# A change to a kernel

A Trainium2 kernel in raw Bass. Each change is traced through the code before it is run; then its result is given, and at the end why.

## The inputs

From the reference program:

~~~python
kernel_name = 'mk_vit_tower_cls_d1_tok_img768_r4_6610c6'
~~~

The reference program's inputs, by name, type and shape:

~~~text
x: float32 [128, 224, 224, 3]
cls_tok: float32 [1, 1, 192]
L0_tok_gamma: float32 [3840]
L0_tok_beta: float32 [3840]
L0_tok_W: float32 [3840, 192]
L0_tok_b: float32 [192]
L0_attn_w_in: float32 [192, 768]
L0_attn_b_in: float32 [768]
L0_attn_w_filt: float32 [64, 192]
L0_attn_b_filt: float32 [192]
L0_attn_w_short: float32 [192, 1, 3]
L0_attn_b_short: float32 [192]
L0_attn_w_out: float32 [192, 192]
L0_attn_b_out: float32 [192]
L0_ffn_weights_in: float32 [21, 192]
L0_ffn_weights_out: float32 [21, 192]
~~~

## The kernel

This version passes the check below. Parts that the changes do not touch are left out, as marked.

~~~python
import numpy as np
import concourse.bass as bass
from concourse import mybir
F32 = mybir.dt.float32
F32R = mybir.dt.float32r
ALU = mybir.AluOpType
ACT = mybir.ActivationFunctionType
AXIS = mybir.AxisListType
NIMG, IMG, CH, PATCH, DIM = 128, 224, 3, 16, 192
GRID = IMG // PATCH
NTOK = GRID * GRID + 1
QUAD = 4
NBATCH = -(-NTOK // QUAD)
PTOK = NBATCH * QUAD
HALF = DIM // 2
# ... lines 16 to 23 left out
NCHUNK = 8
COPY_POOL = (3, 8, 13)
# ... lines 26 to 32 stand in the diff
TAP1L = PTOK - TAP0
HANK = TAP0 + NTOK
GPADW = 424
CG = 8
# ... lines 37 to 42 stand in the diff
COPY_GAP = 1200
# ... lines 44 to 56 left out
def build(nc, x, cls_tok, gamma, beta, W, tok_b, w_in, b_in, w_filt, b_filt, w_short, b_short,
          w_out, b_out, wn_in, wn_out, c_basis, c_count, out):
    def dram(name, shape):
        return nc.dram_tensor(name, shape, F32, kind="Internal").ap()
# ... lines 61 to 67 stand in the diff
        def __init__(self, start):
            self.at = start
        def take(self, name, shape, dt=F32):
            size = 4 * int(np.prod(shape[1:]))
            t = nc.alloc_sbuf_tensor_at(name, shape, dt, offset=self.at)
            self.at += -(-size // 32) * 32
            return t
    base = -(-nc.sbuf_base // 32) * 32
# ... lines 76 to 82 stand in the diff
    taps_b = fixed.take("taps_b", [HALF, 2])
    half_neg = fixed.take("half_neg", [128, 16])
# ... lines 85 to 92 left out
    htile = [r1.take(f"htile{s}", [128, GRID, HCOL]) for s in range(2)]
# ... lines 94 to 107 left out
    bn6 = r1.take("bn6", [128, GRID, 6])
    hvar = r1.take("hvar", [128, GRID])
# ... lines 110 to 126 left out
    node_m = pr2.take("node_mean", [NODEX, 1])
    cls_h = pr2.take("cls_h", [128, HCOL])
# ... lines 129 to 137 stand in the diff
    xn_hi = [r2.take(f"xn_hi{s}", [HALF + 1, 2, QUAD * 128], F32R) for s in range(2)]
# ... lines 139 to 147 stand in the diff
    src0 = [r3.take(f"src0_{s}", [TAP0, CG, 128]) for s in range(2)]
# ... lines 149 to 161 stand in the diff
    rstd4 = [r4.take(f"rstd4_{s}", [128, QUAD]) for s in range(2)]
    logit = r4.take("logit", [128, QUAD, NODEX])
    gel = r4.take("gel", [128, QUAD, NODEX])
    branch = r4.take("branch", [128, QUAD, INNER, 2])
    visit = r4.take("visit", [128, QUAD, NODEX])
    act = r4.take("act", [128, QUAD, NODEX])
    coef = r4.take("coef", [128, QUAD, NODEX])
    tail = r4.take("tail", [128, QUAD])
    coefT = r4.take("coefT", [128, 128])
    assert max(r1.at, r2.at, r3.at, r4.at) <= nc.sbuf_usable_end, (r1.at, r2.at, r3.at, r4.at)
    assert pr.at <= big + 8 * BAND * PITCH and pr2.at <= prep_end, (pr.at, pr2.at, prep_end)
    ps = nc.alloc_psum_tensor("psum", [128, 8, 512], F32)
    S = nc.alloc_semaphore
    BIAS_STEP = 13
# ... lines 176 to 182 stand in the diff
    pads_stored, cls_stored = S("pads_stored"), S("cls_stored")
# ... lines 184 to 190 left out
    h_stored = [S(f"h_stored{s}") for s in range(2)]
# ... lines 192 to 204 stand in the diff
    taps_loaded = [S(f"taps_loaded{s}") for s in range(2)]
# ... lines 206 to 216 stand in the diff
    out_stored = [S(f"out_stored{s}") for s in range(2)]
    def wait(eng, sem, value):
        if not isinstance(value, int) or value > 0:
            eng.wait_ge(sem, value)
    def hold(eng, sem, value):
        if not isinstance(value, int) or value > 0:
            eng.wait_ge(sem, value)
            if not isinstance(value, int):
                eng.sem_inc(carried, 1)
# ... lines 226 to 229 left out
        for hh in range(3):
# ... lines 231 to 269 left out
    def rep(row, n):
        return bass.AP(tensor=row.tensor, offset=row.offset, ap=[[0, n]] + [list(a) for a in row.ap])
    with nc.Block() as block:
        @block.sync
        def _(sp):
# ... lines 275 to 304 left out
            sp.dma_start(short_scr[:, :, PTOK, :], zeros[0:HALF, 0:256].rearrange("p (h b) -> p h b", h=2))\
# ... lines 306 to 313 stand in the diff
                sp.dma_start(node_out[NODEX * q:NODEX * q + NODES, q, :], wn_out).then_inc(small_loaded, 16)
                sp.dma_start(node_out[NODEX * q + NODES:NODEX * (q + 1), q, :],
# ... lines 316 to 350 left out
            sp.wait_ge(pads_stored, 32)
# ... lines 352 to 359 stand in the diff
            def step2(i, s, turn, on):
                if on(0) and on(-1):
                    wait(sp, xn_ready, i)
                    load_hin(i + 1, 1 - s)
                if on(1):
# ... lines 365 to 368 left out
                    for hf in range(2):
                        sp.wait_ge(proj_ready, 2 * b + hf + 1)
# ... lines 371 to 376 stand in the diff
                n = NBATCH // 2
# ... lines 378 to 389 left out
            with sp.Fori(0, NGROUP // 2 - 1) as j:
                for s in range(2):
                    g = 2 * j + s
# ... lines 393 to 415 stand in the diff
        @block.gpsimd
        def _(pool):
            nc.gpsimd.memset(ident[:, :], 0.0).then_inc(ident_set, 1)
            nc.gpsimd.memset(wf[:, :, :], 0.0).then_inc(prep_pool, 1)
            pool.wait_ge(ident_set, 1)
            nc.gpsimd.affine_select(out=ident[:, :], in_=ident[:, :], compare_op=ALU.not_equal, fill=1.0,
# ... lines 422 to 428 stand in the diff
            nc.gpsimd.memset(band[1][:, :, 0:LEAD], 0.0)
# ... lines 430 to 433 left out
            def rsqrt_tokens(hh, s):
                pool.wait_ge(tvar_ready, hh + 1)
                nc.gpsimd.tensor_tensor(trstd[s][:, :], tvar[:, :], half_neg[:, 0:GRID], ALU.pow).then_inc(trstd_ready, 1)
# ... lines 437 to 444 stand in the diff
                    rsqrt_tokens(hh - 1, 1 - s)
                hold(pool, band_loaded[s], 16 * (turn + 1))
# ... lines 447 to 465 left out
# ... lines 466 to 476 stand in the diff
        @block.scalar
        def _(act_e):
# ... lines 479 to 510 left out
            def copy_token(n, s, ww, hh, first):
                act_e.wait_ge(tok_in_psum, n + 1)
                if ww == 0 and not first:
                    wait(act_e, h_ready, hh - 1)
                nc.scalar.activation(praw[s][:, ww, :], ps[:, 4 + ww % 2, 0:WCOL], ACT.Copy).then_inc(tok_copied, 1)
# ... lines 516 to 521 stand in the diff
                if on(0):
                    for hf in range(2):
# ... lines 524 to 528 left out
                        nc.scalar.activation(xnT[s][:, hf, 2:2 + QUAD, :], ps[0:HALF, hf, :], ACT.Copy).then_inc(xnT_ready, 1)
                    for hf in range(2):
# ... lines 531 to 537 stand in the diff
                        if hf == 0:
                            wait(act_e, short_stored[s], 16 * turn)
                        nc.scalar.activation(short[s][:, hf, :], xnT[s][:, hf, 1:1 + QUAD, :], ACT.Identity,
                                             bias=taps_b[:, hf:hf + 1], scale=taps[:, hf, 1:2]).then_inc(centre_ready, 1)
# ... lines 542 to 555 stand in the diff
                for s in range(2):
# ... lines 557 to 559 left out
                    dst = Y[:, 0:NTOK, bass.ds(CG * g, 4)].rearrange("p l (k c) -> p l k c", k=2)
                    nc.scalar.activation(dst, v, ACT.Copy).then_inc(conv_kept_act, 1)
# ... lines 562 to 582 stand in the diff
            count = [0]
            def own(ins):
                count[0] += 1
                ins.then_inc(dve_step, 1)
                dve.wait_ge(dve_step, count[0])
# ... lines 588 to 596 left out
            own(nc.vector.tensor_reduce(node_m[:, :], nodes[:, :], AXIS.X, ALU.add))
# ... lines 598 to 605 stand in the diff
                own(nc.vector.tensor_copy(filt_p[:, hf, SPAD:SPAD + NTOK], ps[0:HALF, hf, 0:NTOK]))
# ... lines 607 to 667 left out
            def finish(hh, s, ww):
# ... lines 669 to 691 left out
                for w in FINISH[1][ww]:
                    dve.wait_ge(h_made, GRID * hh + w + 1)
                    nc.vector.bn_stats(bn6[:, w, :], htile[s][:, w, 0:DIM]).then_inc(bn_made, 1)
# ... lines 695 to 701 stand in the diff
                return hh // 2 if isinstance(hh, int) else turn_of[0]
# ... lines 703 to 706 left out
            def tile_outer(hh, s, turn, first, last):
                turn_of[0] = turn if s == 1 else turn - 1
# ... lines 709 to 714 stand in the diff
                                        ALU.subtract).then_inc(win_split, 1)
            def norm(i, s, turn):
                dve.wait_ge(hin_loaded[s], 16 * (turn + 1))
                if not (isinstance(i, int) and i < 2):
# ... lines 719 to 725 stand in the diff
            def step2(i, s, turn, on):
                if on(0):
                    if on(-1):
                        norm(i + 1, 1 - s, turn + (1 if s == 1 else 0))
                    for hf in range(2):
# ... lines 731 to 737 stand in the diff
# ... lines 738 to 740 left out
                    for hf in range(2):
                        dve.wait_ge(left_ready, 2 * i + hf + 1)
                        nc.vector.scalar_tensor_tensor(short[s][:, hf, :], xnT[s][:, hf, 2:2 + QUAD, :].rearrange("p l b -> p (l b)"),
                                                       taps[:, hf, 2:3], short[s][:, hf, :], ALU.mult, ALU.add).then_inc(short_ready, 1)
                if on(1):
# ... lines 746 to 764 stand in the diff
                    dve.wait_ge(conv_in_psum, 2 * g + 2)
                    v = ps[:, 4 * s + 2:4 * s + 4, 0:2 * NTOK].rearrange("p k (c l) -> p l k c", c=2)[:, ::-1, :, :]
# ... lines 767 to 848 stand in the diff
            pe.wait_ge(ident_set, 2)
            pe.wait_ge(tables_loaded, 16 * 7)
            pe.wait_ge(dve_step, 3)
            for hf in range(2):
                nc.tensor.matmul(ps[0:HALF, hf, 0:NTOK], filt_w[:, hf * HALF:(hf + 1) * HALF], filt_b[:, :], start=True, stop=True)
                last = nc.tensor.transpose(ps[0:HALF, 2 + hf, 0:NODEX], nodes[:, hf * HALF:(hf + 1) * HALF], ident[0:NODEX, 0:NODEX])
# ... lines 855 to 904 left out
            def split3(o, lhs, rhs, hf_list=(0, 1)):
                for hf in hf_list:
                    (ah, al), (bh, bl) = lhs(hf), rhs(hf)
                    nc.tensor.matmul(o, ah, bh, start=(hf == 0), stop=False)
                    nc.tensor.matmul(o, ah, bl, start=False, stop=False)
                    last = nc.tensor.matmul(o, al, bh, start=False, stop=(hf == 1))
                return last
            def step2(i, s, turn, on):
# ... lines 913 to 923 left out
                if on(1):
                    b, p = i - 1, 1 - s
                    def tok(q):
                        return lambda hf: (xn_hi[p][0:K[hf], hf, 128 * q:128 * q + 128], xn_lo[p][0:K[hf], hf, 128 * q:128 * q + 128])
# ... lines 928 to 940 stand in the diff
# ... lines 941 to 943 left out
                                last = split3(ps[0:HALF, mh, :],
# ... lines 945 to 950 left out
            def convolve(g, s, turn, first):
                pe.wait_ge(taps_loaded[s], 48 * (turn + 1))
                for c in range(CG):
# ... lines 954 to 959 left out
# ... lines 960 to 1024 stand in the diff
# ... lines 1025 to 1037 left out
~~~

## The check

Each version is built for the chip and then run in the instruction-level simulator with its race detector on. The run must end, and the outputs must be finite and agree with the reference within bounds. A version can fail by a data race, a semaphore race, a deadlock, NaN or inf, wrong values, a read of memory that it has not written, or a refusal by the build. The simulator fills memory that was never written with NaN and refuses most reads of bytes that still belong to an earlier tile.

## Change 1, to the kernel above

~~~diff
--- before.py
+++ after.py
@@ -26,7 +26,7 @@
 PATCH_SLOT = [2 if w in COPY_POOL else (w - sum(v < w for v in COPY_POOL)) % 2 for w in range(GRID)]
 WCOL = DIM + 2
 KROW = NFEAT // 128
-HCOL = DIM + 2
+HCOL = DIM + 3
 SPAD = NTOK // 2
 TAP0 = 112
 TAP1 = NTOK - TAP0
@@ -37,6 +37,7 @@
 NGROUP = DIM // CG
 FFREQ = 64
 NODES, NODEX = 21, 32
+DIMN = DIM + NODEX
 INNER = 15
 TOK_EPS, LN_EPS = 1e-3, 1e-5
 PIXEL_OF = ((0, 0), (0, -1), (0, 1), (-1, 0), (1, 0))
@@ -61,7 +62,7 @@
     wscr = dram("placed_weights", [NSHIFT * COPY_GAP, DIM])
     filt_scr = dram("padded_filter", [DIM, GPADW])
     h_scr = dram("h_tokens", [NIMG, PTOK, HCOL])
-    gate_scr = dram("gates", [NIMG, PTOK, DIM])
+    gate_scr = dram("gates", [NIMG, PTOK, DIMN])
     proj_scr = dram("x_proj", [PTOK, DIM, NIMG])
     short_scr = dram("x_short", [HALF, 2, PTOK + 4, NIMG])
     class Region:
@@ -76,7 +77,7 @@
     fixed = Region(base)
     ident = fixed.take("ident", [128, 128])
     zeros = fixed.take("zeros", [128, ROWF])
-    w_out_sb = fixed.take("w_out_sb", [HALF + 1, 2, DIM])
+    w_out_sb = fixed.take("w_out_sb", [HALF + 1, 2, DIMN])
     node_out = fixed.take("node_out", [128, QUAD, DIM])
     node_inT = fixed.take("node_inT", [HALF, 2, NODEX])
     taps = fixed.take("taps", [HALF, 2, 3])
@@ -129,9 +130,9 @@
     cls6 = pr2.take("cls6", [128, 6])
     cls_v = pr2.take("cls_v", [128, 1])
     r2 = Region(big)
-    win = r2.take("win", [HALF + 1, 2, 4 * DIM])
-    win_hi = r2.take("win_hi", [HALF + 1, 2, 4 * DIM], F32R)
-    win_lo = r2.take("win_lo", [HALF + 1, 2, 4 * DIM], F32R)
+    win = r2.take("win", [HALF + 1, 2, 3 * DIM + DIMN])
+    win_hi = r2.take("win_hi", [HALF + 1, 2, 3 * DIM + DIMN], F32R)
+    win_lo = r2.take("win_lo", [HALF + 1, 2, 3 * DIM + DIMN], F32R)
     hin = [r2.take(f"hin{s}", [128, QUAD, HCOL]) for s in range(2)]
     xn = [r2.take(f"xn{s}", [128, QUAD, DIM]) for s in range(2)]
     xnT = [r2.take(f"xnT{s}", [HALF, 2, QUAD + 2, 128]) for s in range(2)]
@@ -139,9 +140,10 @@
     xn_lo = [r2.take(f"xn_lo{s}", [HALF + 1, 2, QUAD * 128], F32R) for s in range(2)]
     silu = [r2.take(f"silu{p}", [128, 2, DIM]) for p in range(2)]
     szv = [r2.take(f"szv{p}", [128, 2, DIM]) for p in range(2)]
-    gate = [r2.take(f"gate{s}", [128, QUAD, DIM]) for s in range(2)]
+    gate = [r2.take(f"gate{s}", [128, QUAD, DIMN]) for s in range(2)]
     short = [r2.take(f"short{s}", [HALF, 2, QUAD * 128]) for s in range(2)]
     proj = [r2.take(f"proj{s}", [HALF, 2, QUAD, 128]) for s in range(2)]
+    woT = zeros[0:HALF, 0:2 * (DIM + 1)].rearrange("p (h k) -> p h k", h=2)
     r3 = Region(big)
     Y = r3.take("Y", [128, PTOK, DIM])
     after_y = r3.at
@@ -149,13 +151,13 @@
     src1 = [r3.take(f"src1_{s}", [TAP1L, CG, 128]) for s in range(2)]
     toep = [r3.take(f"toep{s}", [TAP0, CG, HANK]) for s in range(2)]
     r4 = Region(after_y)
-    gy = [r4.take(f"gy{s}", [128, QUAD, DIM]) for s in range(2)]
+    gy = [r4.take(f"gy{s}", [128, QUAD, DIMN]) for s in range(2)]
+    lgh = [r4.take(f"lgh{s}", [128, QUAD, NODEX]) for s in range(2)]
     sh = [r4.take(f"sh{s}", [HALF, 2, QUAD * 128]) for s in range(2)]
     hb = [r4.take(f"hb{s}", [128, QUAD, HCOL]) for s in range(2)]
     h2 = [r4.take(f"h2_{s}", [128, QUAD, DIM]) for s in range(2)]
     ob = [r4.take(f"ob{s}", [128, QUAD, DIM]) for s in range(2)]
-    uT = r4.take("uT", [HALF + 1, 2, QUAD * 128])
-    h2T = r4.take("h2T", [HALF, 2, QUAD * 128])
+    uT = [r4.take(f"uT{s}", [HALF + 1, 2, QUAD * 128]) for s in range(2)]
     bn4 = r4.take("bn4", [128, QUAD, 6])
     mv4 = r4.take("mv4", [128, QUAD, 2])
     var4 = r4.take("var4", [128, QUAD])
@@ -176,7 +178,7 @@
     carried = S("carried")
     phase_left = S("phase_left")
     w_loaded, gb_loaded, tables_loaded, small_loaded = S("w_loaded"), S("gb_loaded"), S("tables_loaded"), S("small_loaded")
-    consts_set, ident_set = S("consts_set"), S("ident_set")
+    consts_set, ident_set, cls_step = S("consts_set"), S("ident_set"), S("cls_step")
     prep_dve, prep_pe, prep_pool = S("prep_dve"), S("prep_pe"), S("prep_pool")
     cleared = S("cleared")
     scaled_stored, filter_stored, shifted_loaded = S("scaled_stored"), S("filter_stored"), S("shifted_loaded")
@@ -192,13 +194,13 @@
     h_made, bn_made = S("h_made"), S("bn_made")
     dve_step = S("dve_step")
     pool_step = S("pool_step")
-    win_loaded, win_split, win_his = S("win_loaded"), S("win_split"), S("win_his")
+    win_loaded, win_split, win_his, win_nodes = S("win_loaded"), S("win_split"), S("win_his"), S("win_nodes")
     hin_loaded = [S(f"hin_loaded{s}") for s in range(2)]
     xn_ready, xnT_in_psum, xnT_ready, xn_hi_ready, xn_lo_ready = (
         S("xn_ready"), S("xnT_in_psum"), S("xnT_ready"), S("xn_hi_ready"), S("xn_lo_ready"))
     halo_ready, centre_ready, short_ready = S("halo_ready"), S("centre_ready"), S("short_ready")
     zv_in_psum, silu_ready, gate_ready = S("zv_in_psum"), S("silu_ready"), S("gate_ready")
-    proj_in_psum, proj_ready = S("proj_in_psum"), S("proj_ready")
+    proj_in_psum, proj_ready, node_kept = S("proj_in_psum"), S("proj_ready"), S("node_kept")
     gate_stored = [S(f"gate_stored{s}") for s in range(2)]
     short_stored = [S(f"short_stored{s}") for s in range(2)]
     proj_stored = [S(f"proj_stored{s}") for s in range(2)]
@@ -206,11 +208,12 @@
     conv_in_psum, conv_kept_act, conv_kept_dve, y_padded = (
         S("conv_in_psum"), S("conv_kept_act"), S("conv_kept_dve"), S("y_padded"))
     gy_loaded = [S(f"gy_loaded{s}") for s in range(2)]
+    hb_loaded = [S(f"hb_loaded{s}") for s in range(2)]
+    wo_turned, wo_copied, wo_nodes = S("wo_turned"), S("wo_copied"), S("wo_nodes")
     y_ready, yT_in_psum, u_ready, mix_in_psum, h2_ready = (
         S("y_ready"), S("yT_in_psum"), S("u_ready"), S("mix_in_psum"), S("h2_ready"))
     var_ready, rstd_ready = S("var_ready"), S("rstd_ready")
-    h2T_in_psum, h2T_ready, logit_in_psum, logit_ready = (
-        S("h2T_in_psum"), S("h2T_ready"), S("logit_in_psum"), S("logit_ready"))
+    lgh_ready, logit_ready = S("lgh_ready"), S("logit_ready")
     gel_ready, coef_ready, coefT_in_psum, coefT_ready = (
         S("gel_ready"), S("coef_ready"), S("coefT_in_psum"), S("coefT_ready"))
     node_in_psum, out_ready, tree_set = S("node_in_psum"), S("out_ready"), S("tree_set")
@@ -306,8 +309,8 @@
                 .then_inc(pads_stored, 16)
             sp.wait_ge(prep_pool, 2)
             sp.dma_start(h_scr[:, 0, :], cls_h[:, :]).then_inc(cls_stored, 16)
-            sp.dma_start(w_out_sb[0:HALF, :, :], w_out.rearrange("(h p) d -> p h d", p=HALF)).then_inc(small_loaded, 16)
-            sp.dma_start(w_out_sb[HALF:HALF + 1, 1, :], rep(b_out, 1)).then_inc(small_loaded, 16)
+            sp.dma_start(w_out_sb[0:HALF, :, 0:DIM], w_out.rearrange("(h p) d -> p h d", p=HALF)).then_inc(small_loaded, 16)
+            sp.dma_start(w_out_sb[HALF:HALF + 1, 1, 0:DIM], rep(b_out, 1)).then_inc(small_loaded, 16)
             sp.dma_start(taps[:, :, :], w_short.rearrange("(h p) o k -> p h (o k)", p=HALF)).then_inc(small_loaded, 16)
             sp.dma_start(taps_b[:, :], b_short.rearrange("(h p) -> p h", p=HALF), allow_slow_non_contiguous=True).then_inc(small_loaded, 16)
             for q in range(QUAD):
@@ -352,8 +355,8 @@
             sp.wait_ge(cls_stored, 16)
             sp.wait_ge(filter_stored, 16)
             leave(sp, 1)
-            sp.dma_start(win[0:HALF, :, :], w_in.rearrange("(h p) n -> p h n", p=HALF)).then_inc(win_loaded, 16)
-            sp.dma_start(win[HALF:HALF + 1, 1, :], rep(b_in, 1)).then_inc(win_loaded, 16)
+            sp.dma_start(win[0:HALF, :, 0:4 * DIM], w_in.rearrange("(h p) n -> p h n", p=HALF)).then_inc(win_loaded, 16)
+            sp.dma_start(win[HALF:HALF + 1, 1, 0:4 * DIM], rep(b_in, 1)).then_inc(win_loaded, 16)
             def load_hin(i, s):
                 sp.dma_start(hin[s][:, :, :], h_scr[:, bass.ds(QUAD * i, QUAD), :]).then_inc(hin_loaded[s], 16)
             load_hin(0, 0)
@@ -371,6 +374,7 @@
                         dst = proj_scr[bass.ds(QUAD * b, QUAD), hf * HALF:(hf + 1) * HALF, :]
                         sp.dma_start(dst.rearrange("l d b -> d l b"), proj[p][:, hf, :, :]).then_inc(proj_stored[p], 16)
                     sp.wait_ge(gate_ready, 2 * b + 2)
+                    sp.wait_ge(node_kept, 2 * b + 2)
                     sp.dma_start(gate_scr[:, bass.ds(QUAD * b, QUAD), :], gate[p][:, :, :]).then_inc(gate_stored[p], 16)
             batches(sp, step2, 1)
             for s in range(2):
@@ -393,23 +397,29 @@
                     sp.wait_ge(conv_in_psum, 2 * g + 2)
                     load_group(g + 2, s)
             leave(sp, 3)
-            def load4(i, s):
+            def load_gates(i, s):
                 sp.dma_start(gy[s][:, :, :], gate_scr[:, bass.ds(QUAD * i, QUAD), :]).then_inc(gy_loaded[s], 16)
                 sp.dma_start(sh[s][:, :, :], short_scr[:, :, bass.ds(QUAD * i + 1, QUAD), :].rearrange("p h l b -> p h (l b)"))\
                     .then_inc(gy_loaded[s], 16)
-                sp.dma_start(hb[s][:, :, :], h_scr[:, bass.ds(QUAD * i, QUAD), :]).then_inc(gy_loaded[s], 16)
-            load4(0, 0)
+            def load_h(i, s):
+                sp.dma_start(hb[s][:, :, :], h_scr[:, bass.ds(QUAD * i, QUAD), :]).then_inc(hb_loaded[s], 16)
+            for i in range(2):
+                load_gates(i, i)
+                load_h(i, i)
             def step4(i, s, turn, on):
-                if on(0) and on(-1):
-                    wait(sp, yT_in_psum, 2 * i)
-                    wait(sp, u_ready, 2 * i)
-                    wait(sp, h2_ready, 2 * i)
-                    load4(i + 1, 1 - s)
+                if on(-2):
+                    sp.wait_ge(yT_in_psum, 2 * i + 2)
+                    sp.wait_ge(u_ready, 2 * i + 2)
+                    sp.wait_ge(lgh_ready, i + 1)
+                    load_gates(i + 2, s)
                 if on(2):
                     b = i - 2
                     sp.wait_ge(out_ready, 2 * b + 2)
                     n = NTOK - QUAD * (NBATCH - 1) if isinstance(b, int) and b == NBATCH - 1 else QUAD
                     sp.dma_start(out[:, bass.ds(QUAD * b, n), :], ob[s][:, 0:n, :]).then_inc(out_stored[s], 16)
+                if on(-2):
+                    sp.wait_ge(h2_ready, 2 * i + 2)
+                    load_h(i + 2, s)
             batches(sp, step4, 2)
             for s in range(2):
                 sp.wait_ge(out_stored[s], 16 * NBATCH // 2)
@@ -422,7 +432,9 @@
                                     base=0, pattern=[[-1, 128]], channel_multiplier=1).then_inc(ident_set, 1)
             pool.wait_ge(prep_dve, 2)
             pool.wait_ge(consts_set, 7)
-            nc.gpsimd.tensor_tensor(cls_h[:, DIM + 1:HCOL], cls_v[:, :], half_neg[:, 0:1], ALU.pow).then_inc(prep_pool, 1)
+            nc.gpsimd.tensor_tensor(cls_h[:, DIM + 1:DIM + 2], cls_v[:, :], half_neg[:, 0:1], ALU.pow).then_inc(cls_step, 1)
+            pool.wait_ge(cls_step, 1)
+            nc.gpsimd.tensor_tensor(cls_h[:, DIM + 2:HCOL], cls_v[:, :], cls_h[:, DIM + 1:DIM + 2], ALU.mult).then_inc(prep_pool, 1)
             pool.wait_ge(prep_dve, 3)
             pool.wait_ge(prep_pe, 4)
             pool.wait_ge(scaled_stored, 32 * PATCH)
@@ -437,8 +449,10 @@
             def rsqrt_h(hh, s):
                 hold(pool, h_ready, hh + 1)
                 nc.gpsimd.tensor_scalar(hvar[:, :], htile[s][:, :, DIM + 1], LN_EPS, None, ALU.add).then_inc(pool_step, 1)
-                pool.wait_ge(pool_step, hh + 1)
-                nc.gpsimd.tensor_tensor(htile[s][:, :, DIM + 1], hvar[:, :], half_neg[:, 0:GRID], ALU.pow)\
+                pool.wait_ge(pool_step, 2 * hh + 1)
+                nc.gpsimd.tensor_tensor(htile[s][:, :, DIM + 1], hvar[:, :], half_neg[:, 0:GRID], ALU.pow).then_inc(pool_step, 1)
+                pool.wait_ge(pool_step, 2 * hh + 2)
+                nc.gpsimd.tensor_tensor(htile[s][:, :, DIM + 2], hvar[:, :], htile[s][:, :, DIM + 1], ALU.mult)\
                     .then_inc(hstat_ready, 1)
             def tile(hh, s, turn, first, last):
                 if not first:
@@ -466,11 +480,24 @@
             leave(pool, 2)
             nc.gpsimd.memset(Y[:, NTOK:PTOK, :], 0.0).then_inc(y_padded, 1)
             leave(pool, 3)
+            def gated(i, s, loads):
+                pool.wait_ge(gy_loaded[s], 32 * loads)
+                nc.gpsimd.tensor_tensor(gy[s][:, :, 0:DIM], gy[s][:, :, 0:DIM], Y[:, bass.ds(QUAD * i, QUAD), :], ALU.mult)\
+                    .then_inc(y_ready, 1)
+            def nodes_of_h(i, s, loads):
+                pool.wait_ge(hb_loaded[s], 16 * loads)
+                wait(pool, logit_ready, i - 1)
+                nc.gpsimd.tensor_tensor(lgh[s][:, :, :], gy[s][:, :, DIM:DIMN],
+                                        hb[s][:, :, DIM + 2:HCOL].to_broadcast([128, QUAD, NODEX]), ALU.mult).then_inc(lgh_ready, 1)
+            gated(0, 0, 1)
+            nodes_of_h(0, 0, 1)
+            gated(1, 1, 1)
             def step4(i, s, turn, on):
+                if on(-2):
+                    gated(i + 2, s, turn + 2)
+                if on(-1):
+                    nodes_of_h(i + 1, 1 - s, turn + s + 1)
                 if on(0):
-                    pool.wait_ge(gy_loaded[s], 48 * (turn + 1))
-                    nc.gpsimd.tensor_tensor(gy[s][:, :, :], gy[s][:, :, :], Y[:, bass.ds(QUAD * i, QUAD), :], ALU.mult)\
-                        .then_inc(y_ready, 1)
                     pool.wait_ge(var_ready, i + 1)
                     nc.gpsimd.tensor_tensor(rstd4[s][:, :], var4[:, :], half_neg[:, 0:QUAD], ALU.pow).then_inc(rstd_ready, 1)
             batches(pool, step4, 0)
@@ -516,6 +543,7 @@
             bands(act_e, tile)
             leave(act_e, 1)
             act_e.wait_ge(win_loaded, 32)
+            act_e.wait_ge(win_nodes, 2)
             nc.scalar.activation(win_hi[0:HALF, 0, :], win[0:HALF, 0, :], ACT.Copy).then_inc(win_his, 1)
             nc.scalar.activation(win_hi[:, 1, :], win[:, 1, :], ACT.Copy).then_inc(win_his, 1)
             def step2(i, s, turn, on):
@@ -531,7 +559,7 @@
                         act_e.wait_ge(xnT_ready, 2 * i + hf + 1)
                         if hf == 0:
                             wait(act_e, proj_in_psum, 2 * i - 2)
-                            wait(act_e, zv_in_psum, 6 * i - 6)
+                            wait(act_e, zv_in_psum, 4 * i - 4)
                         nc.scalar.activation(xn_hi[s][0:HALF, hf, :], xnT[s][:, hf, 2:2 + QUAD, :], ACT.Copy).then_inc(xn_hi_ready, 1)
                     act_e.wait_ge(halo_ready, 5 + i)
                     for hf in range(2):
@@ -542,14 +570,21 @@
                 if on(1):
                     b, p = i - 1, 1 - s
                     for pr_ in range(2):
-                        act_e.wait_ge(zv_in_psum, 6 * b + 3 * pr_ + 1)
-                        nc.scalar.activation(silu[pr_][:, :, :], ps[:, 2 + 3 * pr_, 0:2 * DIM], ACT.Silu).then_inc(silu_ready, 1)
+                        act_e.wait_ge(zv_in_psum, 4 * b + 2 * pr_ + 1)
+                        nc.scalar.activation(silu[pr_][:, :, :], ps[:, 2 + 3 * pr_:4 + 3 * pr_, 0:DIM], ACT.Silu).then_inc(silu_ready, 1)
                         if pr_ == 0:
                             for hf in range(2):
                                 act_e.wait_ge(proj_in_psum, 2 * b + hf + 1)
                                 if hf == 0:
                                     wait(act_e, proj_stored[p], 32 * (turn - 1 if s == 0 else turn))
                                 nc.scalar.activation(proj[p][:, hf, :, :], ps[0:HALF, hf, :], ACT.Copy).then_inc(proj_ready, 1)
+                    for pr_ in range(2):
+                        act_e.wait_ge(zv_in_psum, 4 * b + 2 * pr_ + 2)
+                        if pr_ == 0:
+                            wait(act_e, gate_stored[p], 16 * (turn - 1 if s == 0 else turn))
+                        nc.scalar.activation(gate[p][:, 2 * pr_:2 * pr_ + 2, DIM:DIMN],
+                                             ps[:, 4 + 3 * pr_, 0:2 * DIMN].rearrange("p (l d) -> p l d", l=2)[:, :, DIM:DIMN],
+                                             ACT.Copy).then_inc(node_kept, 1)
             batches(act_e, step2, 1)
             leave(act_e, 2)
             with act_e.Fori(0, NGROUP // 2) as j:
@@ -562,21 +597,17 @@
             leave(act_e, 3)
             def step4(i, s, turn, on):
                 if on(1):
-                    b, p = i - 1, 1 - s
-                    for hf in range(2):
-                        act_e.wait_ge(h2T_in_psum, 2 * b + hf + 1)
-                        if hf == 0:
-                            wait(act_e, logit_in_psum, b)
-                        nc.scalar.activation(h2T[:, hf, :], ps[0:HALF, hf, :], ACT.Copy).then_inc(h2T_ready, 1)
-                    act_e.wait_ge(logit_ready, b + 1)
-                    act_e.wait_ge(rstd_ready, b + 1)
-                    wait(act_e, coef_ready, b)
+                    b = i - 1
+                    act_e.wait_ge(coefT_in_psum, b + 1)
+                    wait(act_e, node_in_psum, 2 * b)
+                    nc.scalar.activation(coefT[:, :], ps[:, 4, 0:128], ACT.Copy).then_inc(coefT_ready, 1)
+                if on(0):
+                    act_e.wait_ge(logit_ready, i + 1)
+                    act_e.wait_ge(rstd_ready, i + 1)
+                    wait(act_e, coef_ready, i)
                     for q in range(QUAD):
                         nc.scalar.activation(gel[:, q, :], logit[:, q, :], ACT.Gelu,
-                                             scale=rstd4[p][:, q:q + 1]).then_inc(gel_ready, 1)
-                    act_e.wait_ge(coefT_in_psum, b + 1)
-                    wait(act_e, node_in_psum, 2 * b)
-                    nc.scalar.activation(coefT[:, :], ps[:, 7, 2 * DIM:512], ACT.Copy).then_inc(coefT_ready, 1)
+                                             scale=rstd4[s][:, q:q + 1]).then_inc(gel_ready, 1)
             batches(act_e, step4, 1)
         @block.vector
         def _(dve):
@@ -598,8 +629,8 @@
             own(nc.vector.tensor_scalar(node_m[:, :], node_m[:, :], 1.0 / DIM, None, ALU.mult))
             own(nc.vector.tensor_scalar(nodes[:, :], nodes[:, :], node_m[:, 0:1], None, ALU.subtract))
             own(nc.vector.bn_stats(cls6[:, :], cls_h[:, 0:DIM]))
-            own(nc.vector.bn_aggr(cls_h[:, DIM:HCOL], cls6[:, :]))
-            own(nc.vector.tensor_scalar(cls_v[:, :], cls_h[:, DIM + 1:HCOL], LN_EPS, None, ALU.add))
+            own(nc.vector.bn_aggr(cls_h[:, DIM:DIM + 2], cls6[:, :]))
+            own(nc.vector.tensor_scalar(cls_v[:, :], cls_h[:, DIM + 1:DIM + 2], LN_EPS, None, ALU.add))
             own(nc.vector.tensor_scalar(cnt_neg[:, :], cnt[:, :], -1.0, None, ALU.mult))
             dve.wait_ge(prep_pe, 1)
             for hf in range(2):
@@ -695,7 +726,7 @@
                 if FINISH[2][ww]:
                     hold(dve, bn_made, GRID * hh + FINISH[2][ww][-1] + 1)
                 for w in FINISH[2][ww]:
-                    ins = nc.vector.bn_aggr(htile[s][:, w, DIM:HCOL], bn6[:, w, :])
+                    ins = nc.vector.bn_aggr(htile[s][:, w, DIM:DIM + 2], bn6[:, w, :])
                 if end:
                     ins.then_inc(h_ready, 1)
             def slot_turn(hh, s):
@@ -709,6 +740,8 @@
                 tile(hh, s, turn, first, last)
             bands(dve, tile_outer)
             leave(dve, 1)
+            nc.vector.memset(win[HALF:HALF + 1, 1, 4 * DIM:], 0.0).then_inc(win_nodes, 1)
+            nc.vector.tensor_copy(win[0:HALF, :, 4 * DIM:], node_inT[:, :, :]).then_inc(win_nodes, 1)
             for hf, parts in ((0, HALF), (1, HALF + 1)):
                 dve.wait_ge(win_his, hf + 1)
                 nc.vector.tensor_tensor(win_lo[0:parts, hf, :], win[0:parts, hf, :], win_hi[0:parts, hf, :].bitcast(F32),
@@ -719,7 +752,7 @@
                     dve.wait_ge(xnT_in_psum, 2 * (i - 1))
                 for q in range(QUAD):
                     ins = nc.vector.tensor_scalar(xn[s][:, q, :], hin[s][:, q, 0:DIM], hin[s][:, q, DIM:DIM + 1],
-                                                  hin[s][:, q, DIM + 1:HCOL], ALU.subtract, ALU.mult)
+                                                  hin[s][:, q, DIM + 1:DIM + 2], ALU.subtract, ALU.mult)
                 ins.then_inc(xn_ready, 1)
             norm(0, 0, 0)
             steps2 = count[0]
@@ -731,7 +764,7 @@
                         dve.wait_ge(xn_hi_ready, 2 * i + hf + 1)
                         if hf == 0:
                             wait(dve, proj_in_psum, 2 * i - 2)
-                            wait(dve, zv_in_psum, 6 * i - 6)
+                            wait(dve, zv_in_psum, 4 * i - 4)
                         nc.vector.tensor_tensor(xn_lo[s][0:HALF, hf, :], xnT[s][:, hf, 2:2 + QUAD, :].rearrange("p l b -> p (l b)"),
                                                 xn_hi[s][0:HALF, hf, :].bitcast(F32), ALU.subtract).then_inc(xn_lo_ready, 1)
                     for hf in range(2):
@@ -746,19 +779,23 @@
                     b, p = i - 1, 1 - s
                     for pr_ in range(2):
                         dve.wait_ge(silu_ready, 2 * b + pr_ + 1)
-                        dve.wait_ge(zv_in_psum, 6 * b + 3 * pr_ + 2)
-                        nc.vector.tensor_tensor(szv[pr_][:, :, :], ps[:, 3 + 3 * pr_, 0:2 * DIM].rearrange("p (l d) -> p l d", l=2),
+                        nc.vector.tensor_tensor(szv[pr_][:, :, :], ps[:, 2 + 3 * pr_:4 + 3 * pr_, DIM:2 * DIM],
                                                 silu[pr_][:, :, :], ALU.mult).then_inc(szv_ready, 1)
                         dve.wait_ge(szv_ready, 2 * b + pr_ + 1)
-                        dve.wait_ge(zv_in_psum, 6 * b + 3 * pr_ + 3)
+                        dve.wait_ge(zv_in_psum, 4 * b + 2 * pr_ + 2)
                         if pr_ == 0:
                             wait(dve, gate_stored[p], 16 * (turn - 1 if s == 0 else turn))
-                        nc.vector.tensor_tensor(gate[p][:, 2 * pr_:2 * pr_ + 2, :],
-                                                ps[:, 4 + 3 * pr_, 0:2 * DIM].rearrange("p (l d) -> p l d", l=2),
+                        nc.vector.tensor_tensor(gate[p][:, 2 * pr_:2 * pr_ + 2, 0:DIM],
+                                                ps[:, 4 + 3 * pr_, 0:2 * DIMN].rearrange("p (l d) -> p l d", l=2)[:, :, 0:DIM],
                                                 szv[pr_][:, :, :], ALU.mult).then_inc(gate_ready, 1)
             left_ready, szv_ready = S("left_ready"), S("szv_ready")
             batches(dve, step2, 1)
             leave(dve, 2)
+            dve.wait_ge(wo_turned, 1)
+            nc.vector.tensor_copy(woT[:, :, :], ps[0:HALF, 0:2, 0:DIM + 1]).then_inc(wo_copied, 1)
+            dve.wait_ge(wo_turned, 2)
+            nc.vector.tensor_copy(w_out_sb[0:HALF, 0, DIM:DIMN], ps[0:HALF, 2, 0:NODEX]).then_inc(wo_nodes, 1)
+            nc.vector.tensor_copy(w_out_sb[:, 1, DIM:DIMN], ps[0:HALF + 1, 3, 0:NODEX]).then_inc(wo_nodes, 1)
             with dve.Fori(0, NGROUP // 2) as j:
                 for s in range(2):
                     g = 2 * j + s
@@ -767,82 +804,100 @@
                     dst = Y[:, 0:NTOK, bass.ds(CG * g + 4, 4)].rearrange("p l (k c) -> p l k c", k=2)
                     nc.vector.tensor_copy(dst, v).then_inc(conv_kept_dve, 1)
             leave(dve, 3)
-            nc.vector.memset(uT[HALF:HALF + 1, 1, :], 1.0).then_inc(tree_set, 1)
+            for s in range(2):
+                nc.vector.memset(uT[s][HALF:HALF + 1, 1, :], 1.0).then_inc(tree_set, 1)
             nc.vector.memset(visit[:, :, :], 1.0).then_inc(tree_set, 1)
             nc.vector.memset(coef[:, :, :], 0.0).then_inc(tree_set, 1)
-            dve.wait_ge(tree_set, 3)
-            tree_step = S("tree_step")
-            TREE = 9
-            def tree(b):
-                def link4(ins, k):
-                    ins.then_inc(tree_step, 1)
-                    dve.wait_ge(tree_step, TREE * b + k + 1)
-                dve.wait_ge(logit_in_psum, b + 1)
-                if not (isinstance(b, int) and b < 1):
-                    dve.wait_ge(gel_ready, QUAD * b)
-                nc.vector.tensor_copy(logit[:, :, :], ps[:, 6, 2 * DIM:512].rearrange("p (q n) -> p q n", q=QUAD))\
-                    .then_inc(logit_ready, 1)
-                dve.wait_ge(logit_ready, b + 1)
-                nc.vector.tensor_scalar(branch[:, :, :, 0], logit[:, :, 0:INNER], 0.0, None, ALU.is_le).then_inc(tree_step, 1)
-                link4(nc.vector.tensor_scalar(branch[:, :, :, 1], logit[:, :, 0:INNER], 0.0, None, ALU.is_gt), 1)
-                p0 = 0
-                for level in range(4):
-                    n = 2 ** level
+            dve.wait_ge(tree_set, 4)
+            stat_step, visit_step, act_step = S("stat_step"), S("visit_step"), S("act_step")
+            def add_short(i, s, loads):
+                dve.wait_ge(gy_loaded[s], 32 * loads)
+                for hf in range(2):
+                    dve.wait_ge(yT_in_psum, 2 * i + hf + 1)
+                    if hf == 0:
+                        wait(dve, mix_in_psum, 2 * i - 2)
+                    nc.vector.tensor_tensor(uT[s][0:HALF, hf, :], ps[0:HALF, hf, :], sh[s][:, hf, :], ALU.add)\
+                        .then_inc(u_ready, 1)
+            def add_h(b, s, k):
+                dve.wait_ge(node_in_psum, 2 * b + k + 1)
+                nc.vector.tensor_tensor(ob[s][:, 2 * k:2 * k + 2, :],
+                                        ps[:, 6 + k, 0:2 * DIM].rearrange("p (l d) -> p l d", l=2),
+                                        h2[s][:, 2 * k:2 * k + 2, :], ALU.add).then_inc(out_ready, 1)
+            VISITS = 6
+            def walk(b, k):
+                if k == 0:
+                    dve.wait_ge(logit_ready, b + 1)
+                elif k > 1:
+                    dve.wait_ge(visit_step, VISITS * b + k)
+                if k < 2:
+                    ins = nc.vector.tensor_scalar(branch[:, :, :, k], logit[:, :, 0:INNER], 0.0, None, (ALU.is_le, ALU.is_gt)[k])
+                else:
+                    n = 2 ** (k - 2)
+                    p0 = n - 1
                     kids = visit[:, :, 2 * p0 + 1:2 * p0 + 1 + 2 * n].rearrange("p q (n c) -> p q n c", c=2)
-                    link4(nc.vector.tensor_tensor(kids, branch[:, :, p0:p0 + n, :],
-                                                  visit[:, :, p0:p0 + n].unsqueeze(3).to_broadcast([128, QUAD, n, 2]),
-                                                  ALU.mult), 2 + level)
-                    p0 += n
+                    ins = nc.vector.tensor_tensor(kids, branch[:, :, p0:p0 + n, :],
+                                                  visit[:, :, p0:p0 + n].unsqueeze(3).to_broadcast([128, QUAD, n, 2]), ALU.mult)
+                ins.then_inc(visit_step, 1)
+            def coefficients(b, between):
                 dve.wait_ge(gel_ready, QUAD * (b + 1))
-                link4(nc.vector.tensor_tensor(act[:, :, 0:NODEX - 1], visit[:, :, 0:NODEX - 1], gel[:, :, 0:NODEX - 1], ALU.mult), 6)
+                dve.wait_ge(visit_step, VISITS * (b + 1))
+                nc.vector.tensor_tensor(act[:, :, 0:NODEX - 1], visit[:, :, 0:NODEX - 1], gel[:, :, 0:NODEX - 1], ALU.mult)\
+                    .then_inc(act_step, 1)
+                between(0)
+                dve.wait_ge(act_step, 2 * b + 1)
+                nc.vector.tensor_reduce(tail[:, :], act[:, :, INNER:NODEX - 1], AXIS.X, ALU.add).then_inc(act_step, 1)
                 wait(dve, coefT_in_psum, b)
                 kids = coef[:, :, 1:NODEX - 1].rearrange("p q (n c) -> p q n c", c=2)
-                link4(nc.vector.tensor_tensor(kids, branch[:, :, :, :],
-                                              act[:, :, 0:INNER].unsqueeze(3).to_broadcast([128, QUAD, INNER, 2]), ALU.mult), 7)
-                link4(nc.vector.tensor_reduce(tail[:, :], act[:, :, INNER:NODEX - 1], AXIS.X, ALU.add), 8)
+                nc.vector.tensor_tensor(kids, branch[:, :, :, :],
+                                        act[:, :, 0:INNER].unsqueeze(3).to_broadcast([128, QUAD, INNER, 2]), ALU.mult)
+                dve.wait_ge(act_step, 2 * b + 2)
                 nc.vector.scalar_tensor_tensor(coef[:, :, NODEX - 1], gel[:, :, NODES - 1], 5.0, tail[:, :], ALU.mult, ALU.add)\
                     .then_inc(coef_ready, 1)
+                between(1)
+            add_short(0, 0, 1)
             def step4(i, s, turn, on):
-                if on(2):
-                    b = i - 2
-                    for k in range(2):
-                        dve.wait_ge(node_in_psum, 2 * b + k + 1)
+                if on(-1):
+                    add_short(i + 1, 1 - s, turn + s + 1)
+                def between(k):
+                    if on(2):
                         if k == 0:
                             wait(dve, out_stored[s], 16 * (turn - 1))
-                        nc.vector.tensor_tensor(ob[s][:, 2 * k:2 * k + 2, :],
-                                                ps[:, 6 + k, 0:2 * DIM].rearrange("p (l d) -> p l d", l=2),
-                                                h2[s][:, 2 * k:2 * k + 2, :], ALU.add).then_inc(out_ready, 1)
+                        add_h(i - 2, s, k)
+                if on(1):
+                    coefficients(i - 1, between)
+                else:
+                    between(0)
+                    between(1)
                 if on(0):
-                    dve.wait_ge(gy_loaded[s], 48 * (turn + 1))
-                    for hf in range(2):
-                        dve.wait_ge(yT_in_psum, 2 * i + hf + 1)
-                        if hf == 0:
-                            wait(dve, mix_in_psum, 2 * i)
-                        nc.vector.tensor_tensor(uT[0:HALF, hf, :], ps[0:HALF, 2 + hf, :], sh[s][:, hf, :], ALU.add)\
-                            .then_inc(u_ready, 1)
-                if on(1):
-                    tree(i - 1)
-                if on(0):
+                    dve.wait_ge(hb_loaded[s], 16 * (turn + 1))
                     for k in range(2):
                         dve.wait_ge(mix_in_psum, 2 * i + k + 1)
-                        if k == 0 and not (isinstance(i, int) and i < 2):
-                            dve.wait_ge(out_ready, 2 * i - 2)
-                            dve.wait_ge(h2T_in_psum, 2 * i - 2)
+                        if k == 0:
+                            wait(dve, out_ready, 2 * i - 2)
                         nc.vector.tensor_tensor(h2[s][:, 2 * k:2 * k + 2, :],
-                                                ps[:, 4 + k, 0:2 * DIM].rearrange("p (l d) -> p l d", l=2),
+                                                ps[:, 2 + k, 0:2 * DIMN].rearrange("p (l d) -> p l d", l=2)[:, :, 0:DIM],
                                                 hb[s][:, 2 * k:2 * k + 2, 0:DIM], ALU.add).then_inc(h2_ready, 1)
+                    dve.wait_ge(lgh_ready, i + 1)
+                    wait(dve, gel_ready, QUAD * i)
+                    nc.vector.tensor_tensor(logit[:, :, :].rearrange("p (k l) n -> p k l n", k=2),
+                                            ps[:, 2:4, 0:2 * DIMN].rearrange("p k (l d) -> p k l d", l=2)[:, :, :, DIM:DIMN],
+                                            lgh[s][:, :, :].rearrange("p (k l) n -> p k l n", k=2), ALU.add).then_inc(logit_ready, 1)
                     dve.wait_ge(h2_ready, 2 * i + 2)
                     for q in range(QUAD):
                         ins = nc.vector.bn_stats(bn4[:, q, :], h2[s][:, q, :])
                     ins.then_inc(stat_step, 1)
+                    walk(i, 0)
+                    walk(i, 1)
                     hold(dve, stat_step, 2 * i + 1)
                     for q in range(QUAD):
                         ins = nc.vector.bn_aggr(mv4[:, q, :], bn4[:, q, :])
                     ins.then_inc(stat_step, 1)
+                    walk(i, 2)
                     dve.wait_ge(stat_step, 2 * i + 2)
                     wait(dve, rstd_ready, i)
                     nc.vector.tensor_scalar(var4[:, :], mv4[:, :, 1], LN_EPS, None, ALU.add).then_inc(var_ready, 1)
-            stat_step = S("stat_step")
+                    for k in range(3, VISITS):
+                        walk(i, k)
             batches(dve, step4, 2)
         @block.tensor
         def _(pe):
@@ -928,13 +983,17 @@
                     pe.wait_ge(xn_hi_ready, 2 * b + 2)
                     pe.wait_ge(xn_lo_ready, 2 * b + 2)
                     for pr_ in range(2):
-                        wait(pe, gate_ready, 2 * (b - 1) + pr_ + 1 if not isinstance(b, int) or b >= 1 else 0)
-                        for part in range(3):
-                            for q in range(2):
-                                c0 = (part + 1) * DIM
-                                last = split3(ps[:, 2 + 3 * pr_ + part, DIM * q:DIM * q + DIM], tok(2 * pr_ + q),
-                                              lambda hf: (win_hi[0:K[hf], hf, c0:c0 + DIM], win_lo[0:K[hf], hf, c0:c0 + DIM]))
-                            last.then_inc(zv_in_psum, 1)
+                        if not isinstance(b, int) or b >= 1:
+                            pe.wait_ge(gate_ready, 2 * (b - 1) + pr_ + 1)
+                            pe.wait_ge(node_kept, 2 * (b - 1) + pr_ + 1)
+                        for q in range(2):
+                            last = split3(ps[:, 2 + 3 * pr_ + q, 0:2 * DIM], tok(2 * pr_ + q),
+                                          lambda hf: (win_hi[0:K[hf], hf, DIM:3 * DIM], win_lo[0:K[hf], hf, DIM:3 * DIM]))
+                        last.then_inc(zv_in_psum, 1)
+                        for q in range(2):
+                            last = split3(ps[:, 4 + 3 * pr_, DIMN * q:DIMN * (q + 1)], tok(2 * pr_ + q),
+                                          lambda hf: (win_hi[0:K[hf], hf, 3 * DIM:], win_lo[0:K[hf], hf, 3 * DIM:]))
+                        last.then_inc(zv_in_psum, 1)
                         if pr_ == 0:
                             for mh in range(2):
                                 if on(0):
@@ -960,65 +1019,60 @@
                     last = nc.tensor.matmul(o, src1[s][0:TAP1, c, :], toep[s][0:TAP1, c, TAP0:TAP0 + NTOK], start=False, stop=True)
                     if c % 4 == 3:
                         last.then_inc(conv_in_psum, 1)
+            pe.wait_ge(small_loaded, 16 * (4 + 2 * QUAD))
+            for dh in range(2):
+                for hf in range(2):
+                    last = nc.tensor.transpose(ps[0:HALF, dh, HALF * hf:HALF * hf + K[hf]],
+                                               w_out_sb[0:K[hf], hf, HALF * dh:HALF * dh + HALF], ident[0:K[hf], 0:K[hf]])
+            last.then_inc(wo_turned, 1)
+            pe.wait_ge(wo_copied, 1)
+            for hf in range(2):
+                for dh in range(2):
+                    last = nc.tensor.matmul(ps[0:K[hf], 2 + hf, 0:NODEX], woT[:, dh, HALF * hf:HALF * hf + K[hf]],
+                                            node_inT[:, dh, :], start=(dh == 0), stop=(dh == 1))
+            last.then_inc(wo_turned, 1)
+            pe.wait_ge(wo_nodes, 2)
             convolve(0, 0, 0, True)
             convolve(1, 1, 0, True)
             with pe.Fori(0, NGROUP // 2 - 1) as j:
                 for s in range(2):
                     convolve(2 * j + 2 + s, s, j + 1, False)
             leave(pe, 3)
-            pe.wait_ge(small_loaded, 16 * (4 + 2 * QUAD))
-            pe.wait_ge(tree_set, 3)
+            pe.wait_ge(tree_set, 4)
+            def turn_y(i, s):
+                pe.wait_ge(y_ready, i + 1)
+                for hf in range(2):
+                    wait(pe, u_ready, 2 * i - 1 + hf if not isinstance(i, int) or i >= 1 else 0)
+                    for q in range(QUAD):
+                        last = nc.tensor.transpose(ps[0:HALF, hf, 128 * q:128 * q + 128],
+                                                   gy[s][:, q, hf * HALF:(hf + 1) * HALF], ident[:, :])
+                    last.then_inc(yT_in_psum, 1)
+            turn_y(0, 0)
             def step4(i, s, turn, on):
-                if on(1):
-                    b, p = i - 1, 1 - s
-                    pe.wait_ge(h2_ready, 2 * b + 2)
-                    wait(pe, h2T_ready, 2 * b)
-                    for hf in range(2):
-                        for q in range(QUAD):
-                            last = nc.tensor.transpose(ps[0:HALF, hf, 128 * q:128 * q + 128],
-                                                       h2[p][:, q, hf * HALF:(hf + 1) * HALF], ident[:, :])
-                        last.then_inc(h2T_in_psum, 1)
+                if on(-1):
+                    turn_y(i + 1, 1 - s)
                 if on(2):
                     b = i - 2
                     pe.wait_ge(coefT_ready, b + 1)
-                    pe.wait_ge(logit_ready, b + 1)
+                    wait(pe, out_ready, 2 * b)
                     for k in range(2):
                         nc.tensor.matmul(ps[:, 6 + k, 0:2 * DIM], coefT[:, :],
                                          node_out[:, 2 * k:2 * k + 2, :].rearrange("p l d -> p (l d)"), start=True, stop=True)\
                             .then_inc(node_in_psum, 1)
                 if on(0):
-                    pe.wait_ge(y_ready, i + 1)
-                    for hf in range(2):
-                        wait(pe, u_ready, 2 * i - 1 + hf if not isinstance(i, int) or i >= 1 else 0)
-                        for q in range(QUAD):
-                            last = nc.tensor.transpose(ps[0:HALF, 2 + hf, 128 * q:128 * q + 128],
-                                                       gy[s][:, q, hf * HALF:(hf + 1) * HALF], ident[:, :])
-                        last.then_inc(yT_in_psum, 1)
-                if on(1):
-                    b = i - 1
-                    pe.wait_ge(h2T_ready, 2 * b + 2)
-                    wait(pe, out_ready, 2 * b)
-                    for q in range(QUAD):
-                        for hf in range(2):
-                            last = nc.tensor.matmul(ps[:, 6, 2 * DIM + NODEX * q:2 * DIM + NODEX * q + NODEX],
-                                                    h2T[:, hf, 128 * q:128 * q + 128], node_inT[:, hf, :],
-                                                    start=(hf == 0), stop=(hf == 1))
-                    last.then_inc(logit_in_psum, 1)
-                if on(0):
                     pe.wait_ge(u_ready, 2 * i + 2)
+                    wait(pe, logit_ready, i)
                     for k in range(2):
-                        wait(pe, h2_ready, 2 * i - 1 + k if not isinstance(i, int) or i >= 1 else 0)
                         for q in range(2):
                             for hf in range(2):
                                 kk = K[hf]
-                                last = nc.tensor.matmul(ps[:, 4 + k, DIM * q:DIM * q + DIM],
-                                                        uT[0:kk, hf, 128 * (2 * k + q):128 * (2 * k + q) + 128],
+                                last = nc.tensor.matmul(ps[:, 2 + k, DIMN * q:DIMN * (q + 1)],
+                                                        uT[s][0:kk, hf, 128 * (2 * k + q):128 * (2 * k + q) + 128],
                                                         w_out_sb[0:kk, hf, :], start=(hf == 0), stop=(hf == 1))
                         last.then_inc(mix_in_psum, 1)
                 if on(1):
-                    b = i - 1
-                    pe.wait_ge(coef_ready, b + 1)
-                    nc.tensor.transpose(ps[:, 7, 2 * DIM:512], coef[:, :, :].rearrange("p q n -> p (q n)"), ident[:, :])\
+                    pe.wait_ge(coef_ready, i)
+                    nc.tensor.transpose(ps[:, 4, 0:128], coef[:, :, :].rearrange("p q n -> p (q n)"), ident[:, :])\
                         .then_inc(coefT_in_psum, 1)
             batches(pe, step4, 2)
 NAMES = ["x", "cls_tok", "L0_tok_gamma", "L0_tok_beta", "L0_tok_W", "L0_tok_b", "L0_attn_w_in", "L0_attn_b_in",
~~~

### Trace

1. The diff in order:
   - HCOL becomes 195, DIMN is 224. `gate_scr`, `w_out_sb`, `win*`, `gate` and `gy` widen.
   - `woT` is a view of `zeros`. `lgh[2]` is new, `uT` gets two slots, `h2T` goes.
   - Semaphores: adds `cls_step, win_nodes, node_kept, hb_loaded, wo_*, lgh_ready, visit_step, act_step`; drops `tree_step` and the h2T and logit-in-PSUM ones.
   - SP: narrower weight loads, a `node_kept` wait, split phase-4 loads two ahead.
   - Pool: third statistics column, `gated`, `nodes_of_h`.
   - ACT: silu over two banks, node columns copied out of banks 4 and 7, coefT from bank 4.
   - DVE: node columns for `win`, the `wo` fold, a reworked step 4.
   - PE: zv in 4 signals per batch, fold, `turn_y`, mix in banks 2 and 3.

2. Third column. `hvar` holds var+eps, DIM+1 then takes its -0.5 power, and DIM+2 is their product, the standard deviation. Waits are `2*hh+1` and `2*hh+2`: for hh=0, 1 and 2; for hh=1, 3 and 4, matching two increments per tile. The cls column waits `cls_step` 1 and then brings `prep_pool` to 2, which SP awaits. The bn_aggr slices are cut to `DIM:DIM + 2`. The pad store of `h_scr` is left out.

3. Is `win` complete before it is read? DMAs write columns 0:768 of rows 0..95 and of row 96 in half 1. DVE writes 768:800 of the same rows. ACT waits `win_loaded` 32 and `win_nodes` 2; DVE's `win_lo` waits `win_his`, which carries both. Row 96 of half 0 is never read. Complete.

4. zv counts. PE increments twice per `pr_`, so 4 per batch. Silu waits 4b+1 and 4b+3, each after both q matmuls of banks 2,3 or 5,6. The gate reads wait 4b+2 and 4b+4. Bank 4 holds 448 columns, under 512. The second q's `start` clears has_written bits over the bank, but q=0's group has ended by then, and the Trainium skill's PSUM page says only bits are cleared, not data. `4 * i - 4` covers batch i-2, the last user of `xn_hi[s]`.

5. Removed wait: DVE's szv no longer waits zv. `silu_ready` follows ACT's own wait for the same signal, which covers both banks. Reuse: PE waits `gate_ready` 2(b-1)+pr+1 and the same `node_kept`, so both readers of bank 4 or 7 are done before overwriting.

6. Do ACT and DVE meet in bank 4 or 7? ACT reads columns 192:224 of each token while DVE reads 0:192, and both wait for the same zv signal. No wait orders one after the other. The Trainium skill's PSUM page counts ScalarE-read with VectorE-read on one bank and quadrant as a collision. For bank 4, ACT first passes silu 1, which waits zv 4b+3, while DVE's gate 0 needs only silu 0, so they are likely apart in time. For bank 7, ACT's second copy follows a short copy, and DVE's gate 1 follows szv 1; closeness is possible. No bytes are written by either, so no data depends on the order; whether the check treats two reads as a bank conflict is not shown. This stays open.

7. Gate store. ACT and DVE write disjoint columns of `gate[p]`; each waits `gate_stored[p]` first; SP waits both at 2b+2. Closed.

8. The fold. `small_loaded` 192 = 12 DMAs (2 w_out, 2 taps, 8 node_out). Transposes fill banks 0,1 columns 0:96 and 96:193; DVE copies 193 columns to `woT`. Are the zeros still wanted? SP waits `pads_stored` 32 before `leave(sp, 1)`; further users are unseen. The matmuls sum dh into banks 2,3 with 96 and 97 rows; DVE copies them after `wo_turned` 2; PE waits `wo_nodes` 2 before convolving. Every byte of `w_out_sb` read by mix is written.

9. Phase-4 loads. For i=0, s=0, turn=0: SP waits yT 2, u 2, lgh 1, then loads gates 2 into slot 0; pool's `gated(2,0,2)` waits 64, two loads of 32. `nodes_of_h(1,1,1)` waits `hb_loaded[1]` 16. For i=1, s=1: `nodes_of_h(2,0,2)` waits 32 and `logit_ready` 1, freeing `lgh[0]`. `load_h(i+2)` waits h2 2i+2 after the lgh wait above it. Last refill: i=47 loads 49. The pair 48,49 must be outside the loop for the earlier `on(-1)` form; `batches` itself is left out.

10. Deadlock by hand at middle i=20. Pool `gated(22)` needs load 22, which needs yT(20), u(20) and lgh(20), all from step 19, and SP's step 19, needing h2(19) and out(17). PE: `turn_y(21)` needs y(21) from pool step 19; node(18) needs coefT(18) from ACT step 19; mix(20) needs u(20) and logit(19); transpose(19) needs coef(19). DVE: short(21), coefficients(19) with gel(19) from ACT step 19, add(18), then mix(20), lgh(20) from pool step 19. ACT step 20: coefT(19), then gel(20). No cycle appears. At i=0 the first `nodes_of_h` and both `gated` precede the loop; at i=51 only node(49), add(49) and SP's store of batch 49 remain.

11. DVE tree. VISITS 6: k=5 waits 6b+5 and writes nodes 15..30. `act` waits 6(b+1). `tail` waits `act_step` 2b+1, and the coef multiply, placed after it, reads `act` already finished; the last coef write waits 2b+2. The multiply has no increment, but the following VectorE op on a strict FIFO engine carries `coef_ready`. `logit` waits gel 4i, so gel(i-1) has read it and `rstd4`. Both `uT` ones rows are set: `tree_set` 4.

12. Phase-4 banks: 0,1 yT, 2,3 mix, 4 coefT, 6,7 nodes. `turn_y(i+1)` waits u 2i+1 and 2i+2; mix waits `logit_ready` i, after h2; node waits out 2b; bank 4 is refilled after PE waited coefT(i-2). No clash.

13. Values. xn times centred nodes times std gives h's part, since the centred nodes remove the mean; the mix columns give w_out and bias times nodes. The sum equals the earlier logit; the hi/lo split keeps nearly all of fp32, so flipped branches are unlikely.

14. Space. r4 after Y sums to 46944 bytes, growth about 2.1 KiB. `ROWF` and most of the r1 takes are on left-out lines, so the total cannot be formed; an assertion failure is a residual risk.

15. Forecast: all counted waits close. The riskiest new accesses are the paired ACT and DVE reads of banks 4 and 7; no line orders them, though `node_kept` plus `gate_ready` guard every write. A pass is the likelier result, with an unordered bank access as the main alternative.

Verdict before the run: it passes the check (chance of passing: 66 in 100).

### Result

The version failed with a data race.

~~~text
PsumBankConflict: PSUM bank conflict (core 0): Activation READ(psum) and the earlier DVE READ(psum) both use PSUM bank 4, partitions 0-31, and nothing orders them: the earlier instruction is DVE instruction #1187 and engine Activation is only synchronized with DVE instructions through #1171.
Prior Instruction I-3521 : DVE TensorTensor wait:S[zv_in_psum]>=2 out=[dt.float32@gate0_124_set:[[896, 128], [224, 2], [1, 192]]] in=[dt.float32@psum_set+2048:[[4096, 128], [224, 2], [1, 192]], dt.float32@szv0_122_set:[[384, 128], [1, 384]]] op=AluOpType.mult  update:S[gate_ready]++1
Current Instruction I-1814 : ACT Activation wait:S[zv_in_psum]>=2 out=[dt.float32@gate0_124_set+192:[[896, 128], [224, 2], [1, 32]]] in=[dt.float32@psum_set+2240:[[4096, 128], [224, 2], [1, 32]], 0, 1, 0] func=ActivationFunctionType.Copy  update:S[node_kept]++1
~~~

## Trying a fix

Step 6 left this open. Activation I-1814 and DVE I-3521 both wait `zv_in_psum` 2 and read bank 4, so nothing orders them. Bank 7 has the same gap. The copy must wait for the matching `gate_ready`, which leaves every count unchanged.

~~~diff
--- before.py
+++ after.py
@@ -581,4 +581,5 @@
                     for pr_ in range(2):
                         act_e.wait_ge(zv_in_psum, 4 * b + 2 * pr_ + 2)
+                        act_e.wait_ge(gate_ready, 2 * b + pr_ + 1)
                         if pr_ == 0:
                             wait(act_e, gate_stored[p], 16 * (turn - 1 if s == 0 else turn))
~~~

DVE's gate reads then finish before ACT reads bank 4 or 7, and PE already waits both counters before refilling. Both silus of batch b precede the new wait, and DVE's work before its gates needs only earlier ACT work, so no cycle appears. No semaphore or space is added. Phase 3 or 4 may hold a fault that this one hid: the peeling in `batches` and the `zeros` alias rest on left-out lines. Chance of passing: 77 in 100.

The patched version passed the check.

The run confirms that one wait on `gate_ready` clears the message and ends in correct outputs; the patched version was not run on a chip. The wait is a real order, so it cures the fault. It keeps the ACT copies and gives up their overlap with DVE's gate multiply of the same `pr_`. The same line orders the bank 7 pair, which no run tested alone. The forecast's remarks on `batches`, `zeros` and space rest on left-out lines.

## Why change 1 failed

The rule comes from the Trainium skill's PSUM page: two engines may not be in one bank and quadrant at once, reads against reads included. The message enforces it by demanding an order.

The passing kernel let DVE alone read banks 4 and 7 there.

By that page a chip is exposed too: overlapping reads raise `PSUM_COLLISION` (status 1004) and mostly return wrong data. Whether these two would overlap is not run.

The trace in hindsight. Step 6 named the exact pair, banks and missing order, then left it open. It assumed that reads without a write are harmless: "No bytes are written by either, so no data depends on the order". The same PSUM page it cited says colliding readers mostly get wrong data, so that inference is false. It also rested on timing: "they are likely apart in time" is no order. The check's text lists data races and does not name a bank conflict, so the PSUM page's rule on two reads was the ground for forecasting a failure.

Step 15 then forecast a pass because every write is guarded, which does not bear on two readers. The bank 7 pair in step 6 has the same form; it is likely a second conflict, not run alone, and the patched version orders it with the same wait. The r4 sum of 46944 bytes in step 14 recounts correctly.

To carry over. When a change moves part of a PSUM bank's evacuation to a second engine, look for a wait between the two engines' accesses to the same bank and 32-partition quadrant, even if both only read and their columns are disjoint. A shared wait on the producing matmul does not order them.
